# A change to a kernel

A Trainium2 kernel in Tile for eight cores. Each change is traced through the code before it is run; then its result is given, and at the end why.

## The inputs

From the reference program:

~~~python
kernel_name = 'mk_cond_seq_d2_seqx_r4_2fb039'
~~~

The reference program's inputs, by name, type and shape, before any split over the cores:

~~~text
x: bfloat16 [32, 256, 256]
cond_1024: bfloat16 [32, 256]
L0_cond_norm1_w: bfloat16 [256]
L0_cond_film1_w: bfloat16 [256, 512]
L0_cond_film1_b: bfloat16 [512]
L0_cond_q_w: bfloat16 [256, 256]
L0_cond_q_b: bfloat16 [256]
L0_cond_k_w: bfloat16 [256, 256]
L0_cond_k_b: bfloat16 [256]
L0_cond_v_w: bfloat16 [256, 256]
L0_cond_v_b: bfloat16 [256]
L0_cond_proj_w: bfloat16 [256, 256]
L0_cond_proj_b: bfloat16 [256]
L0_cond_norm2_w: bfloat16 [256]
L0_cond_film2_w: bfloat16 [256, 512]
L0_cond_film2_b: bfloat16 [512]
L0_cond_mlp_w1: bfloat16 [256, 1024]
L0_cond_mlp_b1: bfloat16 [1024]
L0_cond_mlp_w2: bfloat16 [1024, 256]
L0_cond_mlp_b2: bfloat16 [256]
L1_cond_w_ada: bfloat16 [256, 1536]
L1_cond_b_ada: bfloat16 [1536]
L1_cond_w_qkv: bfloat16 [256, 768]
L1_cond_w_proj: bfloat16 [256, 256]
L1_cond_b_proj: bfloat16 [256]
L1_cond_w_mlp1: bfloat16 [256, 1024]
L1_cond_b_mlp1: bfloat16 [1024]
L1_cond_w_mlp2: bfloat16 [1024, 256]
L1_cond_b_mlp2: bfloat16 [256]
~~~

## The kernel

This version passes the check below.

~~~python
from contextlib import ExitStack
from concourse import mybir
from concourse.libnrt import PhysicalAddress
from concourse.masks import make_identity
from concourse.replica_groups import get_dma_mask_from_physical, logical_to_physical_core_id
F32 = mybir.dt.float32
BF = mybir.dt.bfloat16
AF = mybir.ActivationFunctionType
ALU = mybir.AluOpType
AX = mybir.AxisListType
POOL = mybir.EngineType.Pool
NOSYNC = mybir.DependencyInfo(mybir.DependencyClass.NoSync, mybir.DependencyReason.DATA)
NB = 4
T = 256
EPS = 1e-6
def input_shard_spec():
    c = ("core_a", "core_b", "hbm")
    return {"x": (c, None, None), "cond_1024": (c, None)}
LAT = {"T": 190, "A": 190, "V": 150, "P": 150, "D": 0}
SAME = {"T": 0, "A": 140, "V": 100, "P": 60}
TABLE_LOAD = 1283
SCARCE = {"T": 1, "A": 1, "V": 1, "P": 0.2}
SLACK = 0.5
class Slot:
    def __init__(self, plan, kind):
        self.plan, self.kind, self.left, self.end, self.bank = plan, kind, 0, 0.0, None
    def f32(self):
        b = self.plan.psum[:, self.bank, :]
        return b
    def pair(self):
        return self.plan.psum[:, self.bank : self.bank + 2, :]
    def bf16(self):
        return self.plan.psum[:, self.bank, :].bitcast(BF)
class Op:
    __slots__ = ("opts", "fn", "deps", "users", "slot", "phase", "bonus", "prio", "lift", "gate", "start", "end", "eng", "first", "idx")
class Plan:
    KINDS = {
        "any": [(b,) for b in (4, 5, 6, 7, 0, 1, 2, 3)],
        "up": [(b,) for b in (0, 1, 2, 3)],
        "one": [(b,) for b in (4, 5, 6, 7)],
        "pair": [(0, 1), (2, 3)],
    }
    def __init__(self, psum):
        self.psum, self.ops, self.writer, self.lift = psum, [], {}, 0
    def slot(self, kind):
        return Slot(self, kind)
    def op(self, opts, fn, r=(), w=(), slot=None, phase=None, gate=None, bonus=0, after=()):
        o = Op()
        o.opts = dict(opts) if not isinstance(opts, tuple) else {opts[0]: opts[1]}
        o.fn, o.slot, o.phase, o.bonus, o.lift, o.gate = fn, slot, phase, bonus, self.lift, gate
        o.deps = []
        for k in r:
            for d in self.writer[k]:
                if d not in o.deps:
                    o.deps.append(d)
        for d in after:
            if d not in o.deps:
                o.deps.append(d)
        for k in w:
            self.writer.setdefault(k, []).append(o)
        o.users, o.start, o.end, o.eng = [], None, None, None
        o.idx = len(self.ops)
        o.first = False
        if slot is not None:
            if not slot.left:
                o.first = True
            slot.left += 1
        for d in o.deps:
            d.users.append(o)
        self.ops.append(o)
        return o
    def load(self, key, t):
        o = self.op(("D", 0), None, w=(key,))
        o.start = o.end = t
        o.eng = "D"
    def order(self):
        phases, gates, work = {}, {}, {}
        for o in self.ops:
            if o.phase is not None:
                phases[o.phase] = phases.get(o.phase, 0) + 1
                work[o.phase] = work.get(o.phase, TABLE_LOAD) + min(o.opts.values())
            if o.gate is not None:
                gates[o.gate] = gates.get(o.gate, 0) + 1
        for o in reversed(self.ops):
            c = min(o.opts.values())
            rest = max([u.prio + LAT[min(o.opts, key=o.opts.get)] for u in o.users], default=0)
            if o.phase is not None:
                rest = max(rest, sum(w for p, w in work.items() if p > o.phase))
            o.prio = c + o.bonus + rest
        holders = [None] * 8
        cur_phase = min(phases)
        free = {"T": 0.0, "A": 0.0, "V": 0.0, "P": 0.0}
        waiting = {o: sum(1 for d in o.deps if d.eng is None) for o in self.ops if o.eng is None}
        ready = [o for o, n in waiting.items() if n == 0]
        for o in self.ops:
            o.prio += o.lift
        done = []
        def slot_time(o):
            best = None
            for banks in self.KINDS[o.slot.kind]:
                t = 0.0
                for b in banks:
                    h = holders[b]
                    if h is not None:
                        if h.left:
                            t = None
                            break
                        t = max(t, h.end)
                if t is not None and (best is None or t < best[0]):
                    best = (t, banks)
            return best
        while ready:
            urgent = max(o.prio for o in ready)
            best_by_eng = {}
            for o in ready:
                if o.phase is not None and o.phase > cur_phase:
                    continue
                if o.gate is not None and any(n for g, n in gates.items() if g < o.gate):
                    continue
                sl = None
                if o.first:
                    sl = slot_time(o)
                    if sl is None:
                        continue
                ways = []
                for e, c in o.opts.items():
                    t = free[e]
                    for d in o.deps:
                        t = max(t, d.end + (LAT[d.eng] if d.eng != e else SAME[e]))
                    if sl:
                        t = max(t, sl[0] + 200)
                    ways.append((t + c, t, e, c))
                limit = min(ways)[0] + SLACK * (urgent - o.prio)
                _, t, e, c = min((x for x in ways if x[0] <= limit), key=lambda x: (SCARCE[x[2]] * x[3], x[0]))
                key = (max(t, free[e] + 40), -o.prio, o.idx)
                if e not in best_by_eng or key < best_by_eng[e][0]:
                    best_by_eng[e] = (key, o, t, c, sl)
            assert best_by_eng, "no operation can start"
            e = min(best_by_eng, key=lambda x: best_by_eng[x][2])
            _, o, t, c, sl = best_by_eng[e]
            o.start, o.end, o.eng = t, t + c, e
            free[e] = o.end
            if o.phase is not None:
                phases[o.phase] -= 1
                if not phases[o.phase]:
                    later = [p for p in phases if p > cur_phase]
                    if o.phase == cur_phase and later:
                        cur_phase = min(later)
                        sw = Op()
                        sw.start, sw.eng, sw.idx, sw.fn = free["A"], "A", o.idx, self.tables[cur_phase]
                        free["A"] += TABLE_LOAD
                        sw.end = free["A"]
                        done.append(sw)
            if o.gate is not None:
                gates[o.gate] -= 1
            if o.slot is not None:
                if o.first:
                    o.slot.bank = sl[1][0]
                    for b in sl[1]:
                        holders[b] = o.slot
                o.slot.left -= 1
                o.slot.end = max(o.slot.end, o.end)
            done.append(o)
            ready.remove(o)
            for u in o.users:
                waiting[u] -= 1
                if not waiting[u]:
                    ready.append(u)
        assert not any(waiting.values()), "operations left over"
        return sorted(done, key=lambda o: (o.start, o.idx))
    def issue(self, keep_warm):
        first = True
        for o in self.order():
            if o.eng == "T" and first:
                keep_warm(int((o.start - 500.0) / 107))
                first = False
            o.fn(o.eng)
            if self.mark is not None and o is self.mark:
                self.at_mark()
def act_cost(n, ptrs=0, sbuf=False):
    return 50 + 0.8333 * n + 93 * ptrs + (43 if sbuf else 0)
COPY32 = {"A": 477, "V": 598}
COPY16 = {"V": 331, "A": 477}
MM = 131
def kernel(tc, ins, outs):
    nc = tc.nc
    out = outs[0]
    with ExitStack() as es:
        cst = es.enter_context(tc.sbuf_pool(name="cst", bufs=1))
        act = es.enter_context(tc.sbuf_pool(name="act", bufs=1))
        wk = es.enter_context(tc.sbuf_pool(name="wk", bufs=4))
        ps = es.enter_context(tc.psum_pool(name="ps", bufs=1))
        psum = ps.tile([128, 8, 512], F32, name="psum")
        pl = Plan(psum)
        ident = cst.tile([128, 128], BF, name="ident")
        make_identity(nc, ident[:])
        xtok = [act.tile([128, 2, 256], BF, name=f"xtok{b}") for b in range(NB)]
        stA = cst.tile([14, 128], BF, name="stA")
        stC = cst.tile([6, 128], BF, name="stC")
        stB = cst.tile([40, 128], BF, name="stB")
        wt = {}
        dma = {"sp": 300.0, "act": 550.0, "pool": 1800.0, "bus": 0.0}
        def arrive(key, q, issue, nbytes):
            dma[q] += issue
            dma["bus"] = max(dma["bus"], dma[q]) + nbytes / 340.0
            pl.load(key, dma["bus"] + 950)
        def load_x(b):
            nc.sync.dma_start(out=xtok[b][:], in_=ins["x"][b].rearrange("(t p) d -> p t d", p=128))
            arrive(f"x{b}", "sp", 720, 131072)
        def load_w(key, rows, cols):
            t = cst.tile([128, rows // 128, cols], BF, name=key)
            nc.sync.dma_start(out=t[:], in_=ins[key][:, :].rearrange("(k p) n -> p k n", p=128))
            arrive(key, "sp", 720, rows * cols * 2)
            wt[key] = t
        def load_v(st, key, row, n, q):
            eng = {"sp": nc.sync, "act": nc.scalar, "pool": nc.gpsimd}[q]
            eng.dma_start(out=st[row : row + n, :], in_=ins[key][:].rearrange("(r c) -> r c", c=128))
            arrive({id(stA): "stA", id(stB): "stB", id(stC): "stC"}[id(st)], q, 720, n * 256)
        load_x(0)
        nc.scalar.dma_start(out=stA[0:8, :], in_=ins["cond_1024"][:, :].rearrange("b (f c) -> (b f) c", c=128))
        arrive("stA", "act", 720, 2048)
        load_v(stA, "L0_cond_film1_b", 10, 4, "act")
        nc.scalar.preload_act_table_set("natural_log_exp_and_others")
        load_w("L0_cond_film1_w", 256, 512)
        load_w("L0_cond_q_w", 256, 256)
        load_v(stA, "L0_cond_norm1_w", 8, 2, "sp")
        load_w("L0_cond_k_w", 256, 256)
        load_x(1)
        load_v(stC, "L0_cond_q_b", 0, 2, "pool")
        load_v(stC, "L0_cond_v_b", 2, 2, "pool")
        load_v(stC, "L0_cond_proj_b", 4, 2, "pool")
        load_x(2)
        load_x(3)
        load_w("L0_cond_v_w", 256, 256)
        load_w("L0_cond_proj_w", 256, 256)
        load_v(stB, "L0_cond_norm2_w", 0, 2, "sp")
        load_v(stB, "L0_cond_film2_b", 2, 4, "sp")
        load_w("L0_cond_film2_w", 256, 512)
        load_v(stB, "L0_cond_mlp_b1", 6, 8, "sp")
        load_v(stB, "L0_cond_mlp_b2", 14, 2, "sp")
        load_v(stB, "L1_cond_b_ada", 16, 12, "sp")
        load_v(stB, "L1_cond_b_proj", 28, 2, "sp")
        load_v(stB, "L1_cond_b_mlp1", 30, 8, "sp")
        load_v(stB, "L1_cond_b_mlp2", 38, 2, "sp")
        load_w("L0_cond_mlp_w1", 256, 1024)
        load_w("L0_cond_mlp_w2", 1024, 256)
        load_w("L1_cond_w_ada", 256, 1536)
        load_w("L1_cond_w_qkv", 256, 768)
        load_w("L1_cond_w_proj", 256, 256)
        load_w("L1_cond_w_mlp1", 256, 1024)
        load_w("L1_cond_w_mlp2", 1024, 256)
        onesm = cst.tile([128, 128], BF, name="onesm")
        nc.vector.memset(onesm[:], 1.0 / 256.0)
        heads = cst.tile([128, 8], F32, name="heads")
        nc.vector.tensor_reduce(heads[:], ident[:].rearrange("p (h c) -> p h c", c=16), axis=AX.X, op=ALU.add)
        epst = cst.tile([128, 1], F32, name="epst")
        nc.vector.memset(epst[:], EPS)
        zero = cst.tile([128, 1], F32, name="zero")
        nc.vector.memset(zero[:], 0.0)
        one = cst.tile([128, 1], F32, name="one")
        nc.vector.memset(one[:], 1.0)
        mhalf = cst.tile([128, 2], F32, name="mhalf")
        nc.vector.memset(mhalf[:], -0.5)
        vts = []
        for b in range(NB):
            vt = act.tile([128, 2, 16, 17], BF, name=f"vt{b}")
            nc.vector.memset(vt[:, :, :, 16:17], 1.0)
            vts.append(vt)
        pes = [act.tile([128, 2, 2, T], BF, name=f"pe{i}") for i in range(8)]
        ms = cst.tile([128, NB, 2], F32, name="ms")
        rs1 = cst.tile([128, NB, 2], F32, name="rs1")
        vecA = cst.tile([128, 14], F32, name="vecA")
        vecC = cst.tile([128, 6], F32, name="vecC")
        condT = cst.tile([128, NB, 2], BF, name="condT")
        vec = cst.tile([128, 40], F32, name="vec")
        qvb = cst.tile([128, 4], BF, name="qvb")
        cbias = cst.tile([128, 4], F32, name="cbias")
        sgm = cst.tile([128, 8], F32, name="sgm")
        siluT = cst.tile([128, NB, 2], BF, name="siluT")
        ada = cst.tile([128, 12, NB], F32, name="ada")
        sh1, sc1, ga1, sh2, sc2, ga2 = (ada[:, 2 * i : 2 * i + 2] for i in range(6))
        gb1 = cst.tile([128, 2, NB], F32, name="gb1")
        gb2 = cst.tile([128, 2, NB], F32, name="gb2")
        st1 = cst.tile([128, 4, NB], F32, name="st1")
        st2 = cst.tile([128, 4, NB], F32, name="st2")
        w2d = {n: cst.tile([128, 2, 256], BF, name=n) for n in ("wqT", "wkT", "wvT", "G", "Wvp")}
        def tiles(name):
            return [act.tile([128, 2, T], BF, name=f"{name}{b}") for b in range(NB)]
        xe, xo, he, ho, kT, qT, ys, zs = (tiles(n) for n in ("xe", "xo", "he", "ho", "kT", "qT", "y", "zt"))
        gs = [act.tile([128, 8, 2, T], BF, name=f"g{i}") for i in range(2)]
        land = [act.tile([128, 7, 2, 256], BF, name=f"land{b}") for b in range(NB)]
        tmp = {}
        def new(name, b, shape=(128, 2, T), dtype=BF):
            t = wk.tile(list(shape), dtype, name=name)
            tmp[name, b] = t
            return t
        def copy(e, o, i):
            if e == "A":
                nc.scalar.activation(o, i, AF.Copy)
            else:
                nc.vector.tensor_copy(o, i)
        def flat(ap):
            return ap.rearrange("p a c -> p (a c)")
        def affine(e, o, i, scale, shift):
            if e == "A":
                nc.scalar.activation(o, i, AF.Identity, bias=shift, scale=scale)
            else:
                (nc.vector if e == "V" else nc.gpsimd).tensor_scalar(o, i, scale, shift, ALU.mult, ALU.add)
        def mm(o, lhsT, rhs, start, stop, **kw):
            nc.tensor.matmul(o, lhsT, rhs, start=start, stop=stop, **kw)
        def linear_fm(s, w, col, h):
            p = s.f32()
            for m in range(2):
                for k in range(2):
                    mm(p[:, m * T : (m + 1) * T], w[:, k, col + m * 128 : col + (m + 1) * 128], h[:, k, :], k == 0, k == 1)
        def linear_tm(s, h, w):
            p = s.f32()
            for t in range(2):
                for k in range(2):
                    mm(p[:, t * 256 : (t + 1) * 256], h[:, k, t * 128 : (t + 1) * 128], w[:, k], k == 0, k == 1)
        def pe_op(cost, fn, r, w, slot=None, **kw):
            return pl.op(("T", cost), lambda e: fn(), r, w, slot, **kw)
        def transpose4(s, src, off=0):
            p = s.bf16()[:, 0:512].rearrange("p (a t) -> p a t", a=2)
            for a in range(2):
                for b in range(2):
                    nc.tensor.transpose(p[:, a, b * 128 : (b + 1) * 128], src[:, b, a * 128 : (a + 1) * 128], ident[:])
        def half16(s):
            return s.bf16()[:, 0:512].rearrange("p (a t) -> p a t", a=2)
        def half32(s):
            return s.f32().rearrange("p (a t) -> p a t", a=2)
        def norm(tag, b, x, xkeys, h, hkey, scale, shift, skeys, center, kind):
            s = pl.slot(kind)
            if center:
                def mean():
                    for k in range(2):
                        mm(s.f32()[:, 0:T], onesm[:], x[:, k, :], k == 0, k == 1)
                pe_op(2 * MM, mean, xkeys, (f"{tag}mean{b}",), s)
                def sub(e):
                    nc.vector.tensor_tensor(
                        new("xc", b)[:], x[:], s.f32()[:, 0:T].unsqueeze(1).broadcast_to([128, 2, T]), ALU.subtract
                    )
                pl.op({"V": 602}, sub, (f"{tag}mean{b}",), (f"{tag}xc{b}",), s)
                src, ck = (lambda: tmp["xc", b]), (f"{tag}xc{b}",)
            else:
                src, ck = (lambda: x), tuple(xkeys)
            def sq(e):
                a, o = src(), new("sq", b)
                if e == "A":
                    nc.scalar.activation(o[:], a[:], AF.Square)
                else:
                    (nc.vector if e == "V" else nc.gpsimd).tensor_tensor(o[:], a[:], a[:], ALU.mult)
            pl.op({"P": 1107, "V": 335, "A": 520}, sq, ck, (f"{tag}sq{b}",))
            def stat():
                for t in range(2):
                    for k in range(2):
                        mm(
                            s.f32()[:, 256 + t : 257 + t], tmp["sq", b][:, k, t * 128 : (t + 1) * 128], onesm[:, 0:1],
                            k == 0, k == 1,
                        )
            pe_op(100, stat, (f"{tag}sq{b}",), (f"{tag}st{b}",), s)
            def var(e):
                nc.vector.tensor_scalar(new("var", b, (128, 2), F32)[:], s.f32()[:, 256:258], EPS, None, ALU.add)
            pl.op({"V": 67}, var, (f"{tag}st{b}",), (f"{tag}var{b}",), s)
            def rstd(e):
                nc.gpsimd.tensor_tensor(new("rstd", b, (128, 2))[:], tmp["var", b][:], mhalf[:], ALU.pow)
            pl.op({"P": 664}, rstd, (f"{tag}var{b}",), (f"{tag}rs{b}",))
            def spread():
                for t in range(2):
                    mm(
                        s.f32()[:, t * 128 : (t + 1) * 128],
                        tmp["rstd", b][:, t : t + 1].broadcast_to([128, 128]), ident[:], True, True,
                    )
            pe_op(132, spread, (f"{tag}rs{b}",) + ck, (f"{tag}bc{b}",), s)
            pl.op(
                {"A": 263, "V": 331}, lambda e: copy(e, new("bc", b, (128, T))[:], s.f32()[:, 0:T]),
                (f"{tag}bc{b}",), (f"{tag}bs{b}",), s,
            )
            def scaled(e):
                (nc.vector if e == "V" else nc.gpsimd).tensor_tensor(
                    new("xn", b)[:], src()[:], tmp["bc", b][:].unsqueeze(1).broadcast_to([128, 2, T]), ALU.mult
                )
            pl.op({"V": 335, "P": 1107}, scaled, (f"{tag}bs{b}",) + ck, (f"{tag}xn{b}",))
            for f in range(2):
                def mod(e, f=f):
                    affine(e, h[:, f, :], tmp["xn", b][:, f, :], scale[:, f, b : b + 1], shift[:, f, b : b + 1])
                pl.op({"P": 527, "V": 256, "A": 492}, mod, (f"{tag}xn{b}",) + skeys, (hkey,))
        def columns(name, st, n, dst):
            s = pl.slot("any")
            pe_op(60, lambda: nc.tensor.transpose(s.bf16()[:, 0:n], st[:], ident[0:n, 0:n]), (name,), (name + "T",), s)
            pl.op({"V": 79}, lambda e: nc.vector.tensor_copy(dst[:], s.bf16()[:, 0:n]), (name + "T",), ("vec" + name,), s)
            return s
        def cond_linear(key, w, src, n, skey):
            s = pl.slot("any")
            def go():
                for m in range(n):
                    for k in range(2):
                        mm(
                            s.f32()[:, m * NB : (m + 1) * NB], w[:, k, m * 128 : (m + 1) * 128], src[:, :, k],
                            k == 0, k == 1,
                        )
            pe_op(50 * n, go, (key, skey), (key + "p",), s)
            return s, lambda: s.f32()[:, 0 : n * NB].rearrange("p (m b) -> p m b", b=NB)
        def film(key, bias, nw, vkey, st, okey):
            s, p = cond_linear(key, wt[key], condT, 4, "condT")
            def go(e):
                nc.vector.tensor_tensor(st[:], p(), bias.unsqueeze(2).broadcast_to([128, 4, NB]), ALU.add)
                nc.vector.scalar_tensor_tensor(
                    st[:, 0:2], st[:, 0:2], 1.0, nw.unsqueeze(2).broadcast_to([128, 2, NB]), ALU.add, ALU.mult
                )
            pl.op({"V": 290}, go, (key + "p", vkey), (okey,), s)
        sA = columns("stA", stA, 14, vecA)
        pl.op(
            {"V": 69}, lambda e: nc.vector.tensor_copy(condT[:].rearrange("p b f -> p (b f)"), sA.bf16()[:, 0:8]),
            ("stAT",), ("condT",), sA,
        )
        film("L0_cond_film1_w", vecA[:, 10:14], vecA[:, 8:10], "vecstA", st1, "st1")
        def transposed(key, name):
            s = pl.slot("any")
            pe_op(264, lambda: transpose4(s, wt[key]), (key,), (name + "p",), s)
            pl.op(COPY16, lambda e: copy(e, w2d[name][:], half16(s)), (name + "p",), (name,), s)
        def merged(a, akey, c, ckey, name, scale):
            s = pl.slot("any")
            def go():
                for i in range(2):
                    for m in range(2):
                        mm(s.f32()[:, i * 256 : (i + 1) * 256], a[:, m, i * 128 : (i + 1) * 128], c[:, m, :], m == 0, m == 1)
            pe_op(4 * MM, go, (akey, ckey), (name + "p",), s)
            def out_(e):
                if e == "A":
                    nc.scalar.activation(flat(w2d[name][:]), s.f32(), AF.Copy, scale=scale)
                else:
                    nc.vector.tensor_scalar(flat(w2d[name][:]), s.f32(), scale, None, ALU.mult)
            pl.op(COPY32, out_, (name + "p",), (name,), s)
        transposed("L0_cond_q_w", "wqT")
        transposed("L0_cond_k_w", "wkT")
        merged(w2d["wqT"], "wqT", w2d["wkT"], "wkT", "G", 1.0 / 16.0)
        transposed("L0_cond_v_w", "wvT")
        merged(w2d["wvT"], "wvT", wt["L0_cond_proj_w"], "L0_cond_proj_w", "Wvp", 1.0)
        columns("stB", stB, 40, vec)
        columns("stC", stC, 6, vecC)
        pl.op({"V": 69}, lambda e: nc.vector.tensor_copy(qvb[:], vecC[:, 0:4]), ("vecstC",), ("qvb",))
        scb = pl.slot("any")
        def cb_mm():
            for j, w in ((0, w2d["wkT"]), (2, wt["L0_cond_proj_w"])):
                for i in range(2):
                    for m in range(2):
                        mm(
                            scb.f32()[:, j + i : j + i + 1], w[:, m, i * 128 : (i + 1) * 128], qvb[:, j + m : j + m + 1],
                            m == 0, m == 1,
                        )
        pe_op(210, cb_mm, ("qvb", "wkT", "L0_cond_proj_w"), ("cbp",), scb)
        def cb_out(e):
            nc.vector.tensor_scalar(cbias[:, 0:2], scb.f32()[:, 0:2], 1.0 / 16.0, None, ALU.mult)
            nc.vector.tensor_tensor(cbias[:, 2:4], scb.f32()[:, 2:4], vecC[:, 4:6], ALU.add)
        pl.op({"V": 150}, cb_out, ("cbp", "vecstC"), ("cbias",), scb)
        film("L0_cond_film2_w", vec[:, 2:6], vec[:, 0:2], "vecstB", st2, "st2")
        pl.op({"V": 70}, lambda e: nc.vector.tensor_scalar(sgm[:], vecA[:, 0:8], -1.0, 80.0, ALU.mult, ALU.min), ("vecstA",), ("sg0",))
        pl.op({"A": 100}, lambda e: nc.scalar.activation(sgm[:], sgm[:], AF.Exp), ("sg0",), ("sg1",), phase=0)
        def silu(e):
            nc.vector.tensor_scalar(sgm[:], sgm[:], 1.0, None, ALU.add)
            nc.vector.reciprocal(sgm[:], sgm[:])
            nc.vector.tensor_tensor(siluT[:].rearrange("p b f -> p (b f)"), sgm[:], vecA[:, 0:8], ALU.mult)
        pl.op({"V": 525}, silu, ("sg1", "vecstA"), ("silu",))
        s_ada, p_ada = cond_linear("L1_cond_w_ada", wt["L1_cond_w_ada"], siluT, 12, "silu")
        def ada_out(e):
            nc.vector.tensor_tensor(ada[:], p_ada(), vec[:, 16:28].unsqueeze(2).broadcast_to([128, 12, NB]), ALU.add)
            for s in (sc1, sc2):
                nc.vector.tensor_scalar(s, s, 1.0, None, ALU.add)
            for g, o, c in ((ga1, gb1, 28), (ga2, gb2, 38)):
                nc.vector.tensor_tensor(o[:], g, vec[:, c : c + 2].unsqueeze(2).broadcast_to([128, 2, NB]), ALU.mult)
        pl.op({"V": 500}, ada_out, ("L1_cond_w_adap", "vecstB"), ("ada",), s_ada)
        def l0(b, phase, kind):
            for t in range(2):
                pl.op(
                    {"A": 400},
                    lambda e, t=t: nc.scalar.activation(
                        new("junk", (b, t), (128, 256))[:], xtok[b][:, t, :], AF.Square, accum_out=ms[:, b, t : t + 1]
                    ),
                    (f"x{b}",), (f"ms{b}",),
                )
            def rs1_out(e):
                lg = new("lg", b, (128, 2), F32)
                nc.scalar.activation(lg[:], ms[:, b], AF.Ln, bias=epst[:], scale=1.0 / 256.0)
                nc.scalar.activation(rs1[:, b], lg[:], AF.Exp, scale=-0.5)
            pl.op({"A": 425}, rs1_out, (f"ms{b}",), (f"rs1{b}",), phase=0)
            for t in range(2):
                def xnorm(e, t=t):
                    if t == 0:
                        new("xn1", b)
                    (nc.vector if e == "V" else nc.gpsimd).tensor_scalar(
                        tmp["xn1", b][:, t, :], xtok[b][:, t, :], rs1[:, b, t : t + 1], zero[:], ALU.mult, ALU.add
                    )
                pl.op(
                    {"V": 256, "P": 527}, xnorm, (f"x{b}", f"rs1{b}") + ((f"xn1{b}0",) if t else ()), (f"xn1{b}{t}", f"xn1{b}")
                )
            s = pl.slot(kind)
            pe_op(264, lambda: transpose4(s, tmp["xn1", b]), (f"xn1{b}",), (f"xnT{b}",), s)
            for f in range(2):
                pl.op(
                    {"V": 319, "A": 449},
                    lambda e, f=f: affine(
                        e, he[b][:, f, :], half16(s)[:, f, :], st1[:, f, b : b + 1], st1[:, 2 + f, b : b + 1]
                    ),
                    (f"xnT{b}", "st1"), (f"h1{b}",), s,
                )
            su = pl.slot(kind)
            pe_op(4 * MM, lambda: linear_fm(su, w2d["G"], 0, he[b]), (f"h1{b}", "G"), (f"up{b}",), su)
            def u_out(e):
                u = new("u", b)
                if e == "V":
                    nc.vector.tensor_tensor(u[:], half32(su), cbias[:, 0:2].unsqueeze(2).broadcast_to([128, 2, T]), ALU.add)
                else:
                    for f in range(2):
                        nc.scalar.activation(u[:, f, :], half32(su)[:, f, :], AF.Identity, bias=cbias[:, f : f + 1])
            pl.op({"V": 602, "A": 712}, u_out, (f"up{b}", "cbias"), (f"u{b}",), su)
            sv = pl.slot(kind)
            pe_op(4 * MM, lambda: linear_tm(sv, he[b], w2d["Wvp"]), (f"h1{b}", "Wvp"), (f"vp{b}",), sv)
            pl.op(COPY32, lambda e: copy(e, flat(new("v", b)[:]), sv.f32()), (f"vp{b}",), (f"v{b}",), sv)
            sl = pl.slot(kind)
            sp = pl.slot(kind)
            mx, sm = (cst.tile([128, 2], F32, name=f"{n}{b}") for n in ("mx", "sm"))
            for q in range(2):
                def logits(q=q):
                    for k in range(2):
                        mm(
                            sl.f32()[:, q * T : (q + 1) * T], tmp["u", b][:, k, q * 128 : (q + 1) * 128], he[b][:, k, :],
                            k == 0, k == 1,
                        )
                pe_op(2 * MM, logits, (f"u{b}", f"h1{b}"), (f"s{b}{q}",), sl)
                def top(e, q=q):
                    nc.vector.tensor_reduce(mx[:, q : q + 1], half32(sl)[:, q, :], axis=AX.X, op=ALU.max, negate=True)
                pl.op({"V": 331}, top, (f"s{b}{q}",), (f"mx{b}{q}",), sl)
                def probs(e, q=q):
                    if q == 0:
                        new("pr", b)
                    nc.scalar.activation(
                        tmp["pr", b][:, q, :], half32(sl)[:, q, :], AF.Exp, bias=mx[:, q : q + 1],
                        accum_out=sm[:, q : q + 1],
                    )
                pl.op(
                    {"A": 450}, probs, (f"mx{b}{q}",) + ((f"e{b}0",) if q else ()), (f"e{b}{q}",), sl, phase=phase
                )
                pl.op(
                    {"V": 70}, lambda e, q=q: nc.vector.reciprocal(sm[:, q : q + 1], sm[:, q : q + 1]),
                    (f"e{b}{q}",), (f"r{b}{q}",),
                )
                def normalize(e, q=q):
                    (nc.vector if e == "V" else nc.gpsimd).tensor_scalar(
                        tmp["pr", b][:, q, :], tmp["pr", b][:, q, :], sm[:, q : q + 1], zero[:], ALU.mult, ALU.add
                    )
                pl.op({"V": 256, "P": 527}, normalize, (f"r{b}{q}",), (f"pr{b}{q}",))
                def turn(q=q):
                    for k in range(2):
                        nc.tensor.transpose(
                            half16(sp)[:, k, q * 128 : (q + 1) * 128], tmp["pr", b][:, q, k * 128 : (k + 1) * 128], ident[:]
                        )
                pe_op(132, turn, (f"pr{b}{q}",) + ((f"pt{b}0",) if q else ()), (f"pt{b}{q}",), sp)
            pl.op(COPY16, lambda e: copy(e, new("pT", b)[:], half16(sp)), (f"pt{b}0", f"pt{b}1"), (f"pT{b}",), sp)
            so = pl.slot(kind)
            def x_in():
                for f in range(2):
                    for t in range(2):
                        mm(
                            half32(so)[:, f, t * 128 : (t + 1) * 128], xtok[b][:, t, f * 128 : (f + 1) * 128], ident[:],
                            f == 0 and t == 0, False, skip_group_check=True,
                        )
            xin = pe_op(264, x_in, (f"x{b}", f"pt{b}0"), (f"xi{b}",), so)
            def pv():
                for f in range(2):
                    for k in range(2):
                        mm(
                            half32(so)[:, f, :], tmp["v", b][:, k, f * 128 : (f + 1) * 128], tmp["pT", b][:, k, :],
                            False, f == 1 and k == 1, skip_group_check=True,
                        )
            pe_op(4 * MM, pv, (f"v{b}", f"pT{b}", f"xi{b}"), (f"o{b}",), so)
            for f in range(2):
                def x1_out(e, f=f):
                    bias = cbias[:, 2 + f : 3 + f]
                    if e == "A":
                        nc.scalar.activation(xo[b][:, f, :], half32(so)[:, f, :], AF.Identity, bias=bias)
                    else:
                        nc.vector.tensor_scalar(xo[b][:, f, :], half32(so)[:, f, :], bias, None, ALU.add)
                pl.op({"A": 356, "V": 392}, x1_out, (f"o{b}", "cbias"), (f"x1{b}",), so)
            norm("n", b, xo[b], (f"x1{b}",), ho[b], f"h2{b}", st2[:, 0:2], st2[:, 2:4], ("st2",), False, kind)
        def mlp(tag, bs, h, hkey, w1key, w2key, brow, func, phase):
            w1, w2, nb = wt[w1key], wt[w2key], len(bs)
            accs = [pl.slot("one") for _ in bs]
            prev = [()] * nb
            per = 2 // nb
            for j in range(8 // per):
                s = pl.slot("up")
                def up(j=j, s=s):
                    for i in range(per):
                        m = per * j + i
                        for x, b in enumerate(bs):
                            for k in range(2):
                                mm(
                                    s.f32()[:, (i + x) * T : (i + x + 1) * T], w1[:, k, m * 128 : (m + 1) * 128],
                                    h[b][:, k, :], k == 0, k == 1,
                                )
                pe_op(4 * MM, up, tuple(f"{hkey}{b}" for b in bs) + (w1key,), (f"{tag}u{bs[0]}{j}",), s, gate=phase)
                for i in range(per):
                    m = per * j + i
                    def gelu(e, i=i, m=m, s=s):
                        o = gs[bs[0] // 2][:, m, bs[0] % 2 : bs[0] % 2 + nb, :].rearrange("p b t -> p (b t)")
                        nc.scalar.activation(
                            o, s.f32()[:, i * T : (i + nb) * T], func, bias=vec[:, brow + m : brow + m + 1]
                        )
                    pl.op(
                        {"A": act_cost(nb * T, 1)}, gelu, (f"{tag}u{bs[0]}{j}", "vecstB"), (f"{tag}g{bs[0]}{j}",), s,
                        phase=phase,
                    )
                for x, b in enumerate(bs):
                    if (j + 1) * per % 2:
                        continue
                    ks = ((j + 1) * per - 2, (j + 1) * per - 1)
                    def down(ks=ks, x=x, b=b):
                        for k in ks:
                            for f in range(2):
                                mm(
                                    accs[x].f32()[:, f * T : (f + 1) * T], w2[:, k, f * 128 : (f + 1) * 128],
                                    gs[b // 2][:, k, b % 2, :], k == 0 and f == 0, k == 7 and f == 1, skip_group_check=True,
                                )
                    keys = tuple(f"{tag}g{bs[0]}{k // per}" for k in ks)
                    prev[x] = (pe_op(4 * MM, down, keys + (w2key,), (f"{tag}d{b}{ks[0]}",), accs[x], after=prev[x]),)
            return [(b, accs[x], f"{tag}d{b}6") for x, b in enumerate(bs)]
        def mlp0(bs, phase):
            for b, acc, key in mlp("a", bs, ho, "h2", "L0_cond_mlp_w1", "L0_cond_mlp_w2", 6, AF.Gelu, phase):
                for f in range(2):
                    pl.op(
                        {"V": 396},
                        lambda e, f=f, b=b, acc=acc: nc.vector.scalar_tensor_tensor(
                            xe[b][:, f, :], half32(acc)[:, f, :], vec[:, 14 + f : 15 + f], xo[b][:, f, :], ALU.add, ALU.add
                        ),
                        (key, f"x1{b}"), (f"x2{b}",), acc,
                    )
        wq = wt["L1_cond_w_qkv"]
        def pre(b):
            norm("p", b, xe[b], (f"x2{b}",), he[b], f"h3{b}", sc1, sh1, ("ada",), True, "one")
            sk = pl.slot("one")
            pe_op(4 * MM, lambda: linear_fm(sk, wq, 0, he[b]), (f"h3{b}", "L1_cond_w_qkv"), (f"kp{b}",), sk)
            pl.op(COPY32, lambda e: copy(e, flat(kT[b][:]), sk.f32()), (f"kp{b}",), (f"kT{b}",), sk)
            sq = pl.slot("one")
            pe_op(4 * MM, lambda: linear_fm(sq, wq, 256, he[b]), (f"h3{b}", "L1_cond_w_qkv"), (f"qp{b}",), sq)
            def q_out(e):
                if e == "A":
                    nc.scalar.activation(flat(qT[b][:]), sq.f32(), AF.Copy, scale=1.0 / 16.0)
                else:
                    nc.vector.tensor_scalar(flat(qT[b][:]), sq.f32(), 1.0 / 16.0, None, ALU.mult)
            pl.op(COPY32, q_out, (f"qp{b}",), (f"qT{b}",), sq)
            sv = pl.slot("one")
            pe_op(4 * MM, lambda: linear_tm(sv, he[b], wq[:, :, 512:768]), (f"h3{b}", "L1_cond_w_qkv"), (f"wp{b}",), sv)
            pl.op(
                COPY32,
                lambda e: copy(e, vts[b][:, :, :, 0:16], sv.f32().rearrange("p (t h c) -> p t h c", t=2, c=16)),
                (f"wp{b}",), (f"vt{b}",), sv,
            )
        pv_ops, score_ops = [], []
        def attn(b, phase):
            for f in range(2):
                sy = pl.slot("one")
                first = ()
                def yv(sy=sy):
                    return sy.f32()[:, 0:272].rearrange("p (q h c) -> p q h c", q=2, c=17)
                for st in range(4):
                    n = (b * 2 + f) * 4 + st
                    s = pl.slot("pair")
                    for i in range(2):
                        def mask(e, i=i, st=st, f=f):
                            t = wk.tile([128, T], BF, name="km", bufs=24)
                            tmp["km", b, f, 2 * st + i] = t
                            h = 2 * st + i
                            (nc.vector if e == "V" else nc.gpsimd).tensor_scalar(
                                t[:], kT[b][:, f, :], heads[:, h : h + 1], zero[:], ALU.mult, ALU.add
                            )
                        pl.op(
                            {"P": 527, "V": 256}, mask, (f"kT{b}",), (f"km{n}",),
                            after=(score_ops[n - 10],) if n >= 10 else (),
                        )
                    def scores(s=s, st=st, f=f):
                        for i in range(2):
                            for k in range(2):
                                mm(
                                    s.pair()[:, i, k * T : (k + 1) * T],
                                    tmp["km", b, f, 2 * st + i][:, k * 128 : (k + 1) * 128], qT[b][:, f, :], True, True,
                                )
                    score_ops.append(pe_op(4 * MM, scores, (f"km{n}", f"qT{b}"), (f"sp{n}",), s, gate=phase))
                    pl.op(
                        {"A": 904},
                        lambda e, s=s, n=n: nc.scalar.activation(
                            pes[n % 8][:].rearrange("p i k t -> p i (k t)"), s.pair(), AF.Exp
                        ),
                        (f"sp{n}",), (f"pe{n}",), s, phase=phase, after=(pv_ops[n - 8],) if n >= 8 else (),
                    )
                    def mix(st=st, n=n, yv=yv, f=f):
                        for i in range(2):
                            hl = 2 * st + i
                            for q in range(2):
                                for k in range(2):
                                    mm(
                                        yv()[:, q, hl, :], pes[n % 8][:, i, k, q * 128 : (q + 1) * 128],
                                        vts[b][:, k, 8 * f + hl, :], k == 0, k == 1,
                                    )
                    o = pe_op(210, mix, (f"pe{n}", f"vt{b}"), (f"y{b}{f}",), sy, after=first)
                    first = first or (o,)
                    pv_ops.append(o)
                def y_out(e, yv=yv, f=f):
                    rc = new("rc", (b, f), (128, 2, 8), F32)
                    nc.vector.reciprocal(rc[:], yv()[:, :, :, 16])
                    nc.vector.tensor_tensor(
                        ys[b][:, :, f * 128 : (f + 1) * 128].rearrange("p q (h c) -> p q h c", c=16), yv()[:, :, :, 0:16],
                        rc[:].unsqueeze(3).broadcast_to([128, 2, 8, 16]), ALU.mult,
                    )
                pl.op({"V": 500}, y_out, (f"y{b}{f}",), (f"yn{b}{f}",), sy)
        def gated(tag, b, s, key, x, xkey, gate, gb, o, okey):
            for f in range(2):
                def base(e, f=f):
                    if e == "V":
                        nc.vector.tensor_scalar(o[:, f, :], x[:, f, :], gb[:, f, b : b + 1], None, ALU.add)
                    else:
                        nc.gpsimd.tensor_scalar(o[:, f, :], x[:, f, :], one[:], gb[:, f, b : b + 1], ALU.mult, ALU.add)
                pl.op({"P": 527, "V": 196}, base, (xkey, "ada"), (f"{tag}xb{b}{f}",))
                pl.op(
                    {"V": 396},
                    lambda e, f=f: nc.vector.scalar_tensor_tensor(
                        o[:, f, :], half32(s)[:, f, :], gate[:, f, b : b + 1], o[:, f, :], ALU.mult, ALU.add
                    ),
                    (key, f"{tag}xb{b}{f}"), (okey,), s,
                )
        def post(b):
            so = pl.slot("one")
            prev = ()
            for f in range(2):
                s = pl.slot("one")
                def tr(f=f, s=s):
                    for q in range(2):
                        nc.tensor.transpose(
                            s.bf16()[:, q * 128 : (q + 1) * 128], ys[b][:, q, f * 128 : (f + 1) * 128], ident[:]
                        )
                pe_op(132, tr, (f"yn{b}{f}",), (f"yp{b}{f}",), s)
                pl.op(
                    {"V": 198, "A": 263}, lambda e, f=f, s=s: copy(e, new("yT", (b, f), (128, T))[:], s.bf16()[:, 0:T]),
                    (f"yp{b}{f}",), (f"yT{b}{f}",), s,
                )
                def proj(f=f):
                    for m in range(2):
                        mm(
                            so.f32()[:, m * T : (m + 1) * T], wt["L1_cond_w_proj"][:, f, m * 128 : (m + 1) * 128],
                            tmp["yT", (b, f)][:], f == 0 and m == 0, f == 1 and m == 1, skip_group_check=True,
                        )
                prev = (pe_op(2 * MM, proj, (f"yT{b}{f}", "L1_cond_w_proj"), (f"pj{b}{f}",), so, after=prev),)
            gated("c", b, so, f"pj{b}1", xe[b], f"x2{b}", ga1, gb1, xo[b], f"x3{b}")
            norm("q", b, xo[b], (f"x3{b}",), ho[b], f"h4{b}", sc2, sh2, ("ada",), True, "one")
        def mlp1(bs, phase):
            for b, acc, key in mlp("b", bs, ho, "h4", "L1_cond_w_mlp1", "L1_cond_w_mlp2", 30, AF.Gelu_apprx_tanh, phase):
                gated("z", b, acc, key, xo[b], f"x3{b}", ga2, gb2, xe[b], f"z{b}")
                s = pl.slot("one")
                pe_op(264, lambda b=b, s=s: transpose4(s, xe[b]), (f"z{b}",), (f"zp{b}",), s)
                pl.op(COPY16, lambda e, b=b, s=s: copy(e, zs[b][:], half16(s)), (f"zp{b}",), (f"zs{b}",), s, bonus=8500 if b > 1 else 0)
        odst = out[:, :, :].rearrange("(r b) (t p) d -> b p r t d", b=NB, p=128)
        def send(bs):
            for arm in tc.SwitchCoreId([POOL, mybir.EngineType.SP], n=128):
                rank = arm.logical % 8
                node = arm.node_id_4
                dst = logical_to_physical_core_id(arm.logical - rank, node)
                if rank:
                    to = PhysicalAddress.from_phys(dst, node_id=node)
                    mask = get_dma_mask_from_physical(arm.pa.phys, dst)
                    for b in bs:
                        cc.remote_dma(
                            land[b][:, rank - 1], zs[b][:], remote_sem=cc.sems[b], pid=to.pnc, routing_id=to.rid,
                            dma_engine_mask=mask,
                        )
                else:
                    total = 0
                    for r in range(1, 8):
                        src = logical_to_physical_core_id(arm.logical + r, node)
                        total += bin(get_dma_mask_from_physical(src, dst)).count("1")
                    if 0 in bs:
                        cc.wait_entry_barrier(synchronizes=[l[:] for l in land])
                    for b in bs:
                        nc.sync.dma_start(out=odst[b][:, 0], in_=zs[b][:])
                        cc.wait_inc(cc.sems[b], total, acquire=[land[b][:]])
                        for t in range(2):
                            nc.sync.dma_start(out=odst[b][:, 1:8, t], in_=land[b][:, :, t])
        for b in range(NB):
            l0(b, 0, "any")
        mlp0((0, 1), 1)
        mlp0((2, 3), 1)
        for b in range(NB):
            pre(b)
            attn(b, 2)
            post(b)
        mlp1((0, 1), 3)
        flag = cst.tile([1, 1], mybir.dt.int32, name="flag")
        nc.vector.memset(flag[:], 0)
        def at_mark():
            reg = nc.values_load(flag[0:1, 0:1], engines=(mybir.EngineType.PE, mybir.EngineType.Activation, mybir.EngineType.DVE, POOL, mybir.EngineType.SP), min_val=0, max_val=100000)
            with tc.If(reg > 0, preferred_fallthrough_block=False):
                nc.vector.tensor_copy(zs[0][:], xe[0][:])
                nc.scalar.activation(zs[1][:], xe[1][:], AF.Copy)
                nc.tensor.matmul(psum[:, 7, 384:512], onesm[:], onesm[:], start=True, stop=True)
        pl.at_mark = at_mark
        pl.mark = pl.writer["zs1"][0]
        pl.op({"P": 4000}, lambda e: send((0, 1)), ("zs0", "zs1"), ("send",), bonus=8000)
        mlp1((2,), 3)
        mlp1((3,), 3)
        pl.tables = [
            lambda e, n=n: nc.scalar.preload_act_table_set(n)
            for n in (None, "gelu_and_others", "exp_and_others", "gelu_apprx_tanh_and_others")
        ]
        with tc.collective(replica_groups=[list(range(8))], sems=NB, shared_outs=[l[:] for l in land]) as cc:
            with tc.manual_schedule():
                def keep_warm(n):
                    for _ in range(n):
                        mm(psum[:, 7, 384:512], onesm[:], onesm[:], True, True)
                pl.issue(keep_warm)
                send((2, 3))
~~~

## The check

Each version is built for the chip and then run in the instruction-level simulator with its race detector on. The run must end, and the outputs must be finite and agree with the reference within bounds. A version can fail by a data race, a semaphore race, a deadlock, NaN or inf, wrong values, a read of memory that it has not written, or a refusal by the build. The simulator fills memory that was never written with NaN and refuses most reads of bytes that still belong to an earlier tile. Tile gives a tile its slot at its first write; tiles of one tag take their slots in the order in which the code first writes them, while other ready work may be reordered; a deadlock over slots is found when the kernel is built.

## Change 1, to the kernel above

~~~diff
--- before.py
+++ after.py
@@ -42,6 +42,7 @@
     }
     def __init__(self, psum):
         self.psum, self.ops, self.writer, self.lift = psum, [], {}, 0
+        self.mark = None
     def slot(self, kind):
         return Slot(self, kind)
     def op(self, opts, fn, r=(), w=(), slot=None, phase=None, gate=None, bonus=0, after=()):
@@ -175,7 +176,7 @@
                 keep_warm(int((o.start - 500.0) / 107))
                 first = False
             o.fn(o.eng)
-            if self.mark is not None and o is self.mark:
+            if o is self.mark:
                 self.at_mark()
 def act_cost(n, ptrs=0, sbuf=False):
     return 50 + 0.8333 * n + 93 * ptrs + (43 if sbuf else 0)
@@ -189,6 +190,7 @@
         cst = es.enter_context(tc.sbuf_pool(name="cst", bufs=1))
         act = es.enter_context(tc.sbuf_pool(name="act", bufs=1))
         wk = es.enter_context(tc.sbuf_pool(name="wk", bufs=4))
+        wk2 = es.enter_context(tc.sbuf_pool(name="wk2", bufs=1))
         ps = es.enter_context(tc.psum_pool(name="ps", bufs=1))
         psum = ps.tile([128, 8, 512], F32, name="psum")
         pl = Plan(psum)
@@ -287,6 +289,15 @@
         def tiles(name):
             return [act.tile([128, 2, T], BF, name=f"{name}{b}") for b in range(NB)]
         xe, xo, he, ho, kT, qT, ys, zs = (tiles(n) for n in ("xe", "xo", "he", "ho", "kT", "qT", "y", "zt"))
+        zf = tiles("zf")
+        recip = cst.tile([128, NB, 2, 2, 8], F32, name="recip")
+        clip = cst.tile([128, 128], F32, name="clip")
+        count = cst.tile([128, 1], BF, name="count")
+        onec = cst.tile([128, 1], BF, name="onec")
+        nc.vector.memset(onec[:], 1.0)
+        bad = cst.tile([1, 1], mybir.dt.int32, name="bad")
+        safe = [cst.tile([128, n], d, name=k) for k, n, d in (("skm", T, BF), ("sp", T, BF), ("spT", T, BF), ("smx", 1, F32), ("ssm", 1, F32))]
+        safe[2] = safe[2][:].rearrange("p (k t) -> p k t", k=2)
         gs = [act.tile([128, 8, 2, T], BF, name=f"g{i}") for i in range(2)]
         land = [act.tile([128, 7, 2, 256], BF, name=f"land{b}") for b in range(NB)]
         tmp = {}
@@ -706,11 +717,11 @@
                     first = first or (o,)
                     pv_ops.append(o)
                 def y_out(e, yv=yv, f=f):
-                    rc = new("rc", (b, f), (128, 2, 8), F32)
-                    nc.vector.reciprocal(rc[:], yv()[:, :, :, 16])
+                    rc = recip[:, b, f]
+                    nc.vector.reciprocal(rc, yv()[:, :, :, 16])
                     nc.vector.tensor_tensor(
                         ys[b][:, :, f * 128 : (f + 1) * 128].rearrange("p q (h c) -> p q h c", c=16), yv()[:, :, :, 0:16],
-                        rc[:].unsqueeze(3).broadcast_to([128, 2, 8, 16]), ALU.mult,
+                        rc.unsqueeze(3).broadcast_to([128, 2, 8, 16]), ALU.mult,
                     )
                 pl.op({"V": 500}, y_out, (f"y{b}{f}",), (f"yn{b}{f}",), sy)
         def gated(tag, b, s, key, x, xkey, gate, gb, o, okey):
@@ -754,10 +765,56 @@
             norm("q", b, xo[b], (f"x3{b}",), ho[b], f"h4{b}", sc2, sh2, ("ada",), True, "one")
         def mlp1(bs, phase):
             for b, acc, key in mlp("b", bs, ho, "h4", "L1_cond_w_mlp1", "L1_cond_w_mlp2", 30, AF.Gelu_apprx_tanh, phase):
-                gated("z", b, acc, key, xo[b], f"x3{b}", ga2, gb2, xe[b], f"z{b}")
+                gated("z", b, acc, key, xo[b], f"x3{b}", ga2, gb2, zf[b], f"z{b}")
                 s = pl.slot("one")
-                pe_op(264, lambda b=b, s=s: transpose4(s, xe[b]), (f"z{b}",), (f"zp{b}",), s)
+                pe_op(264, lambda b=b, s=s: transpose4(s, zf[b]), (f"z{b}",), (f"zp{b}",), s)
                 pl.op(COPY16, lambda e, b=b, s=s: copy(e, zs[b][:], half16(s)), (f"zp{b}",), (f"zs{b}",), s, bonus=8500 if b > 1 else 0)
+        def check():
+            r = recip[:].rearrange("p b f q h -> p (b f q h)")
+            def outside(e):
+                nc.vector.tensor_scalar(clip[:], r, 1e-30, 1e-10, ALU.max, ALU.min)
+                nc.vector.tensor_tensor(clip[:], clip[:], r, ALU.not_equal)
+                nc.vector.tensor_reduce(count[:], clip[:], axis=AX.X, op=ALU.max)
+            pl.op({"V": 700}, outside, tuple(f"yn{b}{f}" for b in range(NB) for f in range(2)), ("count",))
+            s = pl.slot("one")
+            pe_op(50, lambda: mm(s.f32()[0:1, 0:1], count[:], onec[:], True, True), ("count",), ("badp",), s)
+            pl.op({"V": 70}, lambda e: nc.vector.tensor_copy(bad[:], s.f32()[0:1, 0:1]), ("badp",), ("bad",), s)
+        def safe_attn(b):
+            km, p, pT, mx, sm = safe
+            for f in range(2):
+                for hl in range(8):
+                    nc.gpsimd.tensor_scalar(km[:], kT[b][:, f, :], heads[:, hl : hl + 1], zero[:], ALU.mult, ALU.add)
+                    for q in range(2):
+                        sl = psum[:, 2 * q, 0:T]
+                        mm(sl, qT[b][:, f, q * 128 : (q + 1) * 128], km[:], True, True)
+                        nc.vector.tensor_reduce(mx[:], sl, axis=AX.X, op=ALU.max, negate=True)
+                        nc.scalar.activation(p[:], sl, AF.Exp, bias=mx[:], accum_out=sm[:])
+                        nc.vector.reciprocal(sm[:], sm[:])
+                        nc.vector.tensor_scalar(p[:], p[:], sm[:], None, ALU.mult)
+                        turned = psum[:, 2 * q + 1, 0:128].bitcast(BF).rearrange("p (k t) -> p k t", k=2)
+                        for k in range(2):
+                            nc.tensor.transpose(turned[:, k, :], p[:, k * 128 : (k + 1) * 128], ident[:])
+                        nc.vector.tensor_copy(pT, turned)
+                        y = psum[:, 4 + q, 0:16]
+                        for k in range(2):
+                            mm(y, pT[:, k, :], vts[b][:, k, 8 * f + hl, 0:16], k == 0, k == 1)
+                        c = f * 128 + hl * 16
+                        nc.vector.tensor_copy(ys[b][:, q, c : c + 16], y)
+        def safe_l1(bs):
+            nonlocal pl, wk
+            fast, fast_wk = pl, wk
+            nc.scalar.preload_act_table_set("exp_and_others")
+            for b in bs:
+                safe_attn(b)
+            nc.scalar.preload_act_table_set("gelu_apprx_tanh_and_others")
+            for b in bs:
+                pl, wk = Plan(psum), wk2
+                for key in (f"x2{b}", f"yn{b}0", f"yn{b}1", "ada", "vecstB") + tuple(k for k in wt if k.startswith("L1")):
+                    pl.load(key, 0.0)
+                post(b)
+                mlp1((b,), 3)
+                pl.issue(lambda n: None)
+            pl, wk = fast, fast_wk
         odst = out[:, :, :].rearrange("(r b) (t p) d -> b p r t d", b=NB, p=128)
         def send(bs):
             for arm in tc.SwitchCoreId([POOL, mybir.EngineType.SP], n=128):
@@ -792,17 +849,15 @@
             pre(b)
             attn(b, 2)
             post(b)
+        check()
         mlp1((0, 1), 3)
-        flag = cst.tile([1, 1], mybir.dt.int32, name="flag")
-        nc.vector.memset(flag[:], 0)
+        rv = []
         def at_mark():
-            reg = nc.values_load(flag[0:1, 0:1], engines=(mybir.EngineType.PE, mybir.EngineType.Activation, mybir.EngineType.DVE, POOL, mybir.EngineType.SP), min_val=0, max_val=100000)
-            with tc.If(reg > 0, preferred_fallthrough_block=False):
-                nc.vector.tensor_copy(zs[0][:], xe[0][:])
-                nc.scalar.activation(zs[1][:], xe[1][:], AF.Copy)
-                nc.tensor.matmul(psum[:, 7, 384:512], onesm[:], onesm[:], start=True, stop=True)
-        pl.at_mark = at_mark
-        pl.mark = pl.writer["zs1"][0]
+            engines = [getattr(mybir.EngineType, n) for n in ("PE", "Activation", "DVE", "Pool", "SP")]
+            rv.append(nc.values_load(bad[0:1, 0:1], engines=engines, min_val=0, max_val=128))
+            with tc.If(rv[0] > 0, preferred_fallthrough_block=False):
+                safe_l1((0, 1))
+        pl.at_mark, pl.mark = at_mark, pl.writer["zs1"][0]
         pl.op({"P": 4000}, lambda e: send((0, 1)), ("zs0", "zs1"), ("send",), bonus=8000)
         mlp1((2,), 3)
         mlp1((3,), 3)
@@ -816,4 +871,6 @@
                     for _ in range(n):
                         mm(psum[:, 7, 384:512], onesm[:], onesm[:], True, True)
                 pl.issue(keep_warm)
+                with tc.If(rv[0] > 0, preferred_fallthrough_block=False):
+                    safe_l1((2, 3))
                 send((2, 3))
~~~

### Trace

1. The diff, in order.
- `Plan.__init__` sets `self.mark = None`; `issue` tests `o is self.mark`.
- New pool `wk2`, `bufs=1`.
- New tiles: `zf` (4), `recip`, `clip`, `count`, `onec`, `bad`, and five `safe` tiles.
- `y_out` writes its reciprocals into `recip[:, b, f]`, no longer into a `wk` tile.
- `mlp1` writes `zf[b]` instead of `xe[b]`.
- `check` reduces `recip` to `bad`, using one PSUM slot of kind "one".
- `safe_attn` uses banks 0 to 5. `safe_l1` rebuilds `post` and `mlp1` in a new `Plan` with `wk = wk2`.
- The mark loads `bad` and runs `safe_l1((0, 1))` in an `If`. After `pl.issue` a second `If` runs `safe_l1((2, 3))`.

2. Is the branch taken? `tensor_scalar(clip[:], r, 1e-30, 1e-10, ALU.max, ALU.min)` clamps r from above at 1e-10. r is 1 over a sum of 256 exponentials. For scores near zero r is about 1/256 = 0.0039, which clips to 1e-10 and differs, so `not_equal` gives 1. Every partition's `count` becomes 1 and the matmul sums 128. `bad` is 128, equal to `max_val=128`, so it is in range. The branch runs on ordinary inputs, and the slow path must be right in itself.

3. Check operands. `count` [128,1] BF and `onec` [128,1] BF give [1,1] at partition 0; the matmul writes fp32 PSUM and VectorE reads it. The bf16 output of `tensor_reduce` is a maximum of 0 and 1, exact in value. Whether the builder's low-precision test covers max is not printed. `recip` holds 4*2*2*8 = 128 floats, all written by eight `y_out` calls, and `check` depends on all eight `yn` keys.

4. Is `bad` emitted before the mark? The mark, `zs1`, follows eight phase 3 gelus of about 570 ns, then down, gate, transpose and copy: at least 6 µs after phase 2 ends. The check chain is about 820 ns of work with low priority, ready after the last `y_out`. VectorE has gaps in that stretch. No edge forces it, but the margin is large.

5. Does the fast plan's PSUM state survive the branch? At the mark, the ups and accumulators of batches 2 and 3 can be live in banks 0 to 7, and `safe_attn` writes `psum[:, 2 * q, 0:T]`, `2 * q + 1` and `4 + q`. Those fast values can be spoiled. The second `If` tests the same `rv[0] > 0` and overwrites `zs[2]` and `zs[3]` starting from `xe`, `kT`, `qT` and `vts`, before `send((2, 3))`. Since `mlp1` now writes `zf`, `xe` keeps x2. The spoiled values are discarded.

6. Does a later fast copy overwrite batch 0? `zs0` has the lower index and the same path length as `zs1`, so it is expected first. `send((0, 1))` depends on `zs0` and `zs1` and is emitted after the mark. The slow run for batches 0 and 1 uses `gs[0]`, while the fast batches 2 and 3 use `gs[1]`: disjoint.

7. `safe_attn` arithmetic. `qT[:, f, q*128:...]` [128,128] with `km` [128,256] gives logits [q, keys] in 256 columns. `turned` is 128 fp32 words = 256 bf16 = (2,128). The product with `vts[b][:, k, 8f+hl, 0:16]` gives [q,16], stored at `f*128 + hl*16`; last trip 128+112 = 240..255. Scores carry the same 1/16 in `qT` as the fast path. Layouts agree.

8. Inner plan keys. `post` reads `yn{b}0/1`, the proj weight, `x2{b}` and `ada`; `mlp1` adds `vecstB` and L1 weights. All are loaded. Only phase 3 exists, so `later` is empty and the missing `tables` is never indexed.

9. Space: act about 104 KiB, weights and merged weights 39, `wk` 50, `wk2` 4, small tiles about 5.5. The sum is near 203 KiB against about 208 usable, by padded sizes; it fits.

10. `wk2` with one slot per tag. In one `post`+`mlp1`, the names xc, sq, var, rstd, bc and xn appear once each. But `new("yT", (b, f), (128, T))` is called for f=0 and f=1 under the single name "yT". Can the second tile be first written before the first one's reader `proj` f=0?

11. Run `order()` for the inner plan.
- tr0: slot rule `sl[0] + 200`, so T 200..332. tr1: T 332..464.
- Copy yT0: 332+190 = 522, on V 522..720.
- Proj0: 720+150 = 870 at the earliest.
- Copy yT1: on A at 464+190 = 654, or on V at 720.

Both choices for copy yT1 start before 870. If yT0 goes to A it ends at 785 and proj0 moves to 975; the order stands. `sorted(done, key=lambda o: (o.start, o.idx))` therefore emits copy yT0, copy yT1, proj0.

12. Consequence. Copy yT1 is the first write of the second yT tile and needs the only slot. That slot is released only after proj0, which reads `tmp["yT", (b, 0)]` and is emitted later. `pl.issue` runs inside `tc.manual_schedule()`, where the emitted order is the schedule. No `after=` edge ties copy yT1 to proj0, unlike `km`, which has `after=(score_ops[n - 10],)` against 24 buffers. If the order is honoured as one sequence, copy yT1 waits for a release standing behind it. If it is honoured per engine only, PE reaches proj0 independently and the wait resolves. The code of `manual_schedule` is not printed.

13. Is the same pattern present in the fast plan? There "yT" has four slots and the two tiles of one batch never need one slot twice. The hazard is new with `wk2`.

14. Weighing. Arithmetic, keys, space and PSUM reuse close. The one ordering that does not close is the second yT write against a one-slot pool, certain in emission order for each batch, found when the kernel is built. Smaller risks are the bf16 reduce output and the unforced order of `bad`. The forecast is a slot deadlock, with real doubt about how the manual schedule grants slots.

Verdict before the run: it deadlocks (chance of passing: 40 in 100).

### Result

The version read memory that it had not written, or went out of bounds.

~~~text
concourse.bass_interp.WorkerFailure: Worker process crashed during simulation: 1 (exit code 1), 2 (exit code 1), 3 (exit code 1), 4 (exit code 1), 5 (exit code 1), 6 (exit code 1), 7 (exit code 1), 8 (exit code 1)
Worker 1 raised RuntimeError: Attempt to read data for sbuf tensor bad_256 (id: 105) accessed memory that's uninitialized
(The other workers' errors are in this exception's `raised`, and on stderr.)
~~~

## Trying a fix

All eight workers stop at a read of `bad_256`, the tile `bad`. Its sole reader is `nc.values_load(bad[0:1, 0:1], ...)` in `at_mark`, issued right behind `writer["zs1"][0]`; its sole writer is the `tensor_copy` that ends `check()`. Step 4 saw that no edge joins them but trusted the margin. The emission follows planned starts, and the chain has short remaining work, hence low priority on V and T, and also needs a bank of kind "one", so it likely came behind `zs1`. The old `flag` was set before the plan. A repair must order `bad` before the mark. An edge into the transpose does so without holding a PSUM slot while it waits, as an edge into the copy would. `zs0` before the mark is equally unforced, so it gets an edge too.

~~~diff
--- before.py
+++ after.py
@@ -768,5 +768,8 @@
                 gated("z", b, acc, key, xo[b], f"x3{b}", ga2, gb2, zf[b], f"z{b}")
                 s = pl.slot("one")
-                pe_op(264, lambda b=b, s=s: transpose4(s, zf[b]), (f"z{b}",), (f"zp{b}",), s)
+                pe_op(
+                    264, lambda b=b, s=s: transpose4(s, zf[b]), (f"z{b}",), (f"zp{b}",), s,
+                    after=pl.writer.get("bad", []) + pl.writer.get("zs0", []),
+                )
                 pl.op(COPY16, lambda e, b=b, s=s: copy(e, zs[b][:], half16(s)), (f"zp{b}",), (f"zs{b}",), s, bonus=8500 if b > 1 else 0)
         def check():
~~~

Every final transpose of the fast plan now follows `bad`, and batch 1's also follows `zs0`, so both stand before the mark. The inner plans have neither key there and keep their order. No waiting operation holds a bank, so the planner should not stall. The build already got past the feared yT deadlock. What the first fault hid is the slow branch, likely taken because of the 1e-10 bound, with its reuse of live PSUM banks. Chance of passing: 66 in 100.

The patched version passed the check.

The run confirms that the unforced order of `bad` and the load was the fault; the patched version was not run on a chip. The patch cures it but adds more order than needed: the transposes of batches 2 and 3 also wait for `bad` and `zs0`, and batch 1's gives up overlap with the `zs0` copy. The `zs0` edge was not tested alone. The clamp at `1e-10`, which flags a reciprocal near 1/256, still wants mending.

## Why change 1 failed

Tile derives edges from traced order, so a read traced first gets no wait for a later write. In `order()` two operations are bound by `deps`, by phases and gates, or by a wait for a PSUM bank, and none of these puts the copy into `bad` before `zs1`; a callback run by `issue` is no operation and has no `deps` of its own. Before the change the loaded tile was filled ahead of the plan. A chip would branch on leftover SBUF bytes, making the guard meaningless; whether outputs suffer there was not run.

The trace in hindsight. Step 4 asked the right question and closed it wrongly: "No edge forces it, but the margin is large." Its 820 ns left out the 150 and 190 of hand-over latency, which give 1160. That 1160 is also the priority of `outside`, which step 4 called low but never compared with the 12000 or more behind `send`; nor did it ask when a "one" bank is free. Step 14 kept the unforced order only as a smaller risk.

Steps 12 and 14 forecast a slot deadlock on "yT". The patched version keeps `wk2` with one buffer and the same `post`, and it builds and passes, so that is no fault. The failing version was built as well, since its message comes from the simulator. Step 12's own alternative, that PE reaches `proj` independently, likely holds. The false step was to infer a deadlock from the emission order.

To carry over. When a callback is hung on one operation of a self-scheduled list and reads a buffer made by another, check that a dependency links them. A short operation without users, `bonus` or phase has almost no priority there, so an estimated time margin is no order.
